# A change to a kernel

A Trainium2 kernel in raw Bass. Each change is traced through the code before it is run; then its result is given, and at the end why.

## The inputs

The reference program's inputs, by name, type and shape:

~~~text
x: float32 [64, 64, 1024]
cond_512: float32 [64, 128]
L0_cond_weights: float32 [4, 64, 64, 3]
L0_cond_biases: float32 [4, 64]
L0_cond_mod_w: float32 [4, 64, 128]
L0_cond_mod_b: float32 [4, 64]
L1_cond_weights: float32 [4, 64, 64, 3]
L1_cond_biases: float32 [4, 64]
L1_cond_mod_w: float32 [4, 64, 128]
L1_cond_mod_b: float32 [4, 64]
L2_cond_weights: float32 [4, 64, 64, 3]
L2_cond_biases: float32 [4, 64]
L2_cond_mod_w: float32 [4, 64, 128]
L2_cond_mod_b: float32 [4, 64]
L3_cond_weights: float32 [4, 64, 64, 3]
L3_cond_biases: float32 [4, 64]
L3_cond_mod_w: float32 [4, 64, 128]
L3_cond_mod_b: float32 [4, 64]
~~~

## The kernel

This version passes the check below. Parts that the changes do not touch are left out, as marked.

~~~python
from contextlib import ExitStack
import numpy as np
import concourse.bass as bass
from concourse import mybir
F32 = mybir.dt.float32
F32R = mybir.dt.float32r
ALU = mybir.AluOpType
ACT = mybir.ActivationFunctionType
IDENT = ACT.Identity
NB, C, L, SD = 64, 64, 1024, 128
NBLK, NLAY, K = 4, 4, 3
NL = NBLK * NLAY
SCALE = 1.0 / float(np.sqrt(C * K ** 2))
EPS = 1e-8
M = L // 2
XW = M + 1
ZPAD = 2
GS = 8
NG = NB // GS
NR = 3
QS = 4
STEPS = [(p % NG, p // NG) for p in range(NG * NBLK)]
NS = len(STEPS)
NN = NS * GS
NQ = NN // QS
V_LEAD, G_LEAD = 7, 4
V_LATE, G_LATE = {0: -3, 2: 1}, {1: 0}
NW = 2
FIRST_EDGES, EDGE_SLOT, EDGE_STEPS = 48, 4, (0, 3, 5, 7)
GATHER, APPLY = 1, 2
PARTS = (slice(2, 3), slice(0, 2), slice(3, 4))
NPART = len(PARTS)
BUILD = {36: 0, 40: 1}
BUILD_FIRST = {28: 0, 32: 1}
SQUARES, STYLE, DEMOD, NEWTON, TABLES, BIAS_U, BIAS_S, SPLIT_W, R_TAP0, R_TAP1, R_TAP2, SPLIT_R, RECIP = range(13)
SETUP_SLOTS = {16: (SQUARES, R_TAP0), 17: (STYLE,), 18: (DEMOD,), 19: (RECIP, R_TAP1), 20: (NEWTON,), 22: (R_TAP2,),
               23: (TABLES,), 24: (SPLIT_W,), 25: (BIAS_U, SPLIT_R), 26: (BIAS_S,)}
FIRST_BIAS = {8: BIAS_U, 10: BIAS_S}
OFF_MW, OFF_W1T, OFF_W2, OFF_WT, OFF_W1N, OFF_W0 = 0, 256, 448, 704, 1280, 1472
PACK = OFF_WT
WALL = OFF_W0 + 4 * C
YT, OT, ST = 0, 8 * C, 17 * C
NSET = 4 * C
TABS = NB + 2 * NL + 7 * K + 2 * 8 * K
SMALL = TABS + K * C
LT = {2: 0, 0: 1, 3: 2}
NJ = 7
RJ = slice(1, 6)
ALLBLUR = [1, 6, 15, 20, 15, 6, 1]
ZP, OP, VG, EP = 0, 2, 4, 6
def blur_table():
    t = np.zeros((2 * C, NJ * K), np.float32)
    for half in range(2):
        for j in range(NJ):
            for c in range(K):
                i = 2 * j - 8 - half + 4 + c
                if -6 <= 2 * j - 8 - half <= 2 and 0 <= i < 7:
                    t[half * C:(half + 1) * C, j * K + c] = ALLBLUR[i] / 32.0
    return t
# ... lines 60 to 76 left out
def build(nc, x, ends, pack, taps, w3in, small, sets, out):
    ctx = ExitStack()
    with ctx:
        def sb(name, shape, dt=F32):
            return ctx.enter_context(nc.sbuf_tensor(name, shape, dt))
        def sem(name):
            return ctx.enter_context(nc.semaphore(name))
        ps = ctx.enter_context(nc.psum_tensor("ps", [128, 8, 512], F32))
# ... lines 85 to 92 left out
        w2d = sb("w2d", [128, NW, 4, C], F32R)
        rh = sb("rh", [128, NW, NJ, C], F32R)
        rl = sb("rl", [128, NW, NJ, C], F32R)
        w2dl = sb("w2dl", [128, NW, 4, C], F32R)
        rd = sb("rd", [128, NW, NJ, C], F32R)
        rdl = sb("rdl", [128, NW, NJ, C], F32R)
        names = ["S0", "T1", "bz", "bx", "E1", "E2", "D3", "ub", "sbb", "c3"]
        tab = {n: sb(f"t_{n}", [128, NBLK, NB]) for n in names}
        Bk = sb("Bk", [128, NBLK + 1, NB])
        X = sb("X", [128, NR * GS, XW])
        xh = [sb(f"xh{i}", [128, XW + 1], F32R) for i in range(3)]
        xl = [sb(f"xl{i}", [128, XW + 1], F32R) for i in range(3)]
        zh = [sb(f"zh{i}", [128, M + 4], F32R) for i in range(2)]
        zl = [sb(f"zl{i}", [128, M + 4], F32R) for i in range(2)]
        w3q = sb("w3q", [128, 2, QS, C])
        w3h = sb("w3h", [128, 2, QS, C], F32R)
        w3l = sb("w3l", [128, QS, C], F32R)
        vf = sb("vf", [128, 3, QS, C])
        vh = sb("vh", [128, 4, QS, C], F32R)
        vl = sb("vl", [128, 2, QS, C], F32R)
        gp = sb("gp", [128, QS, 4, C])
        gh = [sb(f"gh{i}", [128, QS // 2, 8, C], F32R) for i in range(3)]
        gl = [sb(f"gl{i}", [128, QS // 2, 8, C], F32R) for i in range(3)]
        xr = sb("xr", [128, NB, 8])
        xe = sb("xe", [128, NB, 8])
        ze = sb("ze", [128, NB, 8])
        ye = sb("ye", [128, NB, 10])
        se = sb("se", [128, 8, NB])
        xo = sb("xo", [128, NB, 2])
        uq = sb("uq", [128, NB])
        oe = sb("oe", [128, NB, 2])
        en = sb("en", [128, 2, NB, 2])
        LC = NLAY * C
        scr = sb("scr", [128, LC * (K + 6) + 2 * NJ * C + 8 * C])
        def xcols(lo, n):
            return scr[:, lo:lo + n]
        wsq = xcols(0, LC * K)[0:C].rearrange("p (l t c) -> p l t c", l=NLAY, t=K)
        wsum = wsq[:, :, 0, :]
        ssq = xcols(LC * K, LC)[0:C].rearrange("p (l b) -> p l b", l=NLAY)
        sall, dall, var, tmp = (xcols(LC * K + (1 + i) * LC, LC).rearrange("p (l b) -> p l b", l=NLAY) for i in range(4))
        bv = xcols(LC * (K + 5), 3 * NB)[0:C].rearrange("p (i b) -> p i b", i=3)
        rf = [xcols(LC * (K + 6) + i * NJ * C, NJ * C).rearrange("p (j c) -> p j c", j=NJ) for i in range(2)]
        etmp = xcols(LC * (K + 6) + 2 * NJ * C, 8 * C).rearrange("p (j c) -> p j c", j=8)
        styleT = misc[:, 0:NB]
        vec = misc[:, NB:NB + 2 * NL]
        coef = misc[:, NB + 2 * NL:NB + 2 * NL + 7 * K]
        ecoef = misc[:, NB + 2 * NL + 7 * K:TABS].rearrange("p (i j t) -> p i j t", i=2, t=K)
        w2first = misc[0:C, TABS:SMALL].rearrange("p (t c) -> p t c", t=K)
        mwT = pk[:, :, OFF_MW:OFF_W1T].rearrange("p k (l c) -> p k l c", l=NLAY)
        w1T = pk[:, :, OFF_W1T:OFF_W2].rearrange("p k (t c) -> p k t c", t=K)
        w2f = pk[:, :, OFF_W2:OFF_WT].rearrange("p k (j c) -> p k j c", j=4)
        wT2 = pk[:, :, OFF_WT:OFF_W1N].rearrange("p k (l t c) -> p k l t c", l=3, t=K)
        wT = wT2[0:C]
        w1n = pk[:, :, OFF_W1N:OFF_W0].rearrange("p k (t c) -> p k t c", t=K)
        w0f = pk[:, :, OFF_W0:WALL].rearrange("p k (j c) -> p k j c", j=4)
        yt = pk[:, :, YT:YT + 8 * C].rearrange("p k (j c) -> p k j c", j=8)
        ot = pk[:, :, OT:OT + 8 * C].rearrange("p k (j c) -> p k j c", j=8)
        st_ = pk[:, :, ST:ST + NSET].rearrange("p k (j c) -> p k j c", j=4)
        s = {n: sem(f"s_{n}") for n in [
            "c_small", "w3in",
            "w2hi", "w0hi", "wl", "w2l", "w0l", "rf", "rhi", "rl", "rt", "rdd", "S0", "wsq", "w1t", "w2f", "wa", "w0f", "wb", "w3rest",
            "ws", "Sp", "sq", "Dp", "var", "rcp", "sqrt", "e2", "warm",
            "Sp2", "sall", "wsq2", "sq2", "Dp2", "Dp01",
            "bv1", "bp1", "bv2", "bp2", "tabs",
            "z0", "bx0",
            "xhi", "xlo", "conv0", "zhi", "zlo", "convg", "cglast", "xnew", "xlast", "olast",
            "xb", "oed", "ety", "eto",
            "w3q", "w3h", "w3l", "V", "vf", "vh", "vh2", "vl", "G", "gp0", "gp", "gh0", "ghs0", "glr0", "gl0", "gh", "ghs", "glr", "gl",
            "xend", "xr", "xg", "zE", "zv", "ze", "yE", "yv", "ye", "sE", "sv", "se", "oE", "ov", "en",
            "eap",
            "dve_set", "chp"]}
        s_pack = [sem(f"s_pack{k}") for k in range(NBLK)]
        s_taps = [sem(f"s_taps{k}") for k in range(NBLK)]
        s_sets = [sem(f"s_sets{k}") for k in range(NBLK)]
        NP = NR * GS // 2
        s_in = [sem(f"s_in{i}") for i in range(NP)]
        s_out = [sem(f"s_out{i}") for i in range(NP)]
        def where(n):
            st, i = divmod(n, GS)
            g, k = STEPS[st]
            return st, k, g * GS + i, n % (NR * GS)
        def pair_of(n):
            return n // 2 % NP, n // (NR * GS) + 1
        def applied(st):
            return max(0, st - NG + 1)
        def v_at(n):
            if n in V_LATE or n in V_LATE.values():
                return (V_LATE[n] + V_LEAD) // QS if n in V_LATE else None
            q, i = divmod(n + V_LEAD, QS)
            return q if i == 0 and 0 <= q < NQ else None
        def g_at(n):
            if n in G_LATE or n in G_LATE.values():
                return (G_LATE[n] + G_LEAD) // QS if n in G_LATE else None
            q, i = divmod(n + G_LEAD, QS)
            return q if i == 0 and 0 <= q < NQ else None
        def edge_at(n):
            for k in range(NBLK):
                i = n - k * NB - (EDGE_SLOT if k else FIRST_EDGES)
                if i in EDGE_STEPS:
                    return k, EDGE_STEPS.index(i)
            return None, None
        def ends_at(n):
            for k in range(NBLK):
                if n == (k * NB + GATHER if k else FIRST_EDGES - 3):
                    return k
            return None
        def finished_at(n):
            first = (NBLK - 1) * NB
            start = first + EDGE_SLOT + EDGE_STEPS[-1] + 1
            done, at = [], first
            for i in range(start, n + 1):
                done = list(range(at, min(at + 4, i - 1, NN)))
                at += len(done)
            return done
        def loads_at(n):
            last = (NBLK - 1) * NB + NR * GS
            for m in (n + 10, n + 13):
                if m % GS == 0 and NR * GS <= m < NN and (m >= last) == (m == n + 10):
                    return range(m, m + GS, 2)
            return ()
        def setup_at(n):
            k, i = n // NB + 1, n % NB
            return (k, SETUP_SLOTS.get(i, ())) if k < NBLK else (None, ())
        def build_at(n):
            k, i = n // NB, n % NB
            at = [(0, BUILD_FIRST[n])] if n in BUILD_FIRST else []
            return at + ([(k + 1, BUILD[i])] if i in BUILD and k + 1 < NBLK else [])
        def sets_at(n):
            k, i = n // NB, n % NB
            if n == max(BUILD_FIRST) + 1:
                return 0
            return k + 1 if i == max(BUILD) + 1 and k + 1 < NBLK else None
# ... lines 225 to 227 left out
            def load(n):
                p, use = pair_of(n)
                st, k, b, sl = where(n)
                if use > 1:
                    sp.wait_ge(s_out[p], 32 * (use - 1))
                    if where(n - NR * GS)[1] < NBLK - 1:
                        sp.wait_ge(s["xr"], st - NR + 1)
                if k >= 1:
                    q, made = pair_of(n - NB)
                    sp.wait_ge(s_out[q], 32 * made)
                src = out if k else x
                sp.dma_start(X[:, sl:sl + 2, :], src[b:b + 2].rearrange("b p m -> p b m")).then_inc(s_in[p], 16)
# ... lines 240 to 276 left out
                    sp.dma_start(xe[:, :, :], ends).then_inc(s["xend"], 16)
            for n in range(NN + 4):
                if n < NN and sets_at(n) is not None:
                    k = sets_at(n)
                    sp.wait_ge(s["eto"], k + 1)
                    sp.dma_start(pk[:, k, ST:ST + NSET], sets[k]).then_inc(s_sets[k], 16)
                if 1 <= n <= (NBLK - 1) * NB:
                    store(n - 1)
                for m in finished_at(n):
                    store(m)
                for m in loads_at(n):
                    load(m)
            for n in range(NN - NR * GS, NN, 2):
                p, use = pair_of(n)
                sp.wait_ge(s_out[p], 32 * use)
            sp.wait_ge(s["olast"], 16)
        @block.tensor
        def _(pe):
            fl = ps[:, EP:EP + 2, :].rearrange("p k n -> p (k n)")
            def twice(at, n, a, b, first=True, last=True):
                for h in range(2):
                    m = pe.matmul(fl[h * C:(h + 1) * C, at:at + n], a, b, start=first, stop=last, skip_group_check=True)
                return m
            def setup(k, stage):
                if stage == STYLE:
                    pe.wait_ge(s_pack[k], 16)
                    pe.wait_ge(s["bv2"], k)
                    if k >= 2:
                        pe.wait_ge(s["sv"], k)
                    for l in range(NLAY):
                        m = twice(l * NB, NB, mwT[:, k, l, :], styleT)
                    m.then_inc(s["Sp"], 1)
                elif stage == DEMOD:
                    pe.wait_ge(s["sq"], k + 1)
                    pe.wait_ge(s["ws"], k)
                    pe.wait_ge(s["tabs"], k)
                    if k >= 2:
                        pe.wait_ge(s["ov"], k)
                    for l in range(NLAY):
                        m = twice(512 + l * NB, NB, wsum[:, 3 if l == 1 else LT[l], :], ssq[:, l, :])
                    m.then_inc(s["Dp"], 1)
                elif stage == BIAS_U:
                    pe.wait_ge(s["bv1"], k + 1)
                    for t in range(K):
                        m = pe.matmul(fl[0:C, 0:NB], wT[:, k, LT[2], t, :], bv[:, 0, :],
                                      start=(t == 0), stop=(t == K - 1), skip_group_check=True)
                    if k >= 1:
                        for t in range(K):
                            m = twice(NB, NB, wT[:, k, LT[0], t, :], bv[:, 2, :], t == 0, t == K - 1)
                    m.then_inc(s["bp1"], 1)
                elif stage == BIAS_S:
                    pe.wait_ge(s["bv2"], k + 1)
                    for t in range(K):
                        m = twice(512, NB, wT[:, k, LT[3], t, :], bv[:, 1, :], t == 0, t == K - 1)
                    m.then_inc(s["bp2"], 1)
            def first_styles(layers):
                for l in layers:
                    m = twice(l * NB, NB, mwT[:, 0, l, :], styleT)
                return m
            def first_demod(layers):
                for l in layers:
                    for t in range(K):
                        m = twice(512 + l * NB, NB, wsq[:, 3 if l == 1 else LT[l], t, :], ssq[:, l, :], t == 0, t == K - 1)
                return m
            pe.wait_ge(s["c_small"], 16)
            pe.wait_ge(s_pack[0], 16)
            first_styles((2,)).then_inc(s["Sp2"], 1)
            pe.wait_ge(s["wsq2"], 1)
            pe.wait_ge(s["sq2"], 1)
            first_demod((2,)).then_inc(s["Dp2"], 1)
            first_styles((3, 1, 0)).then_inc(s["Sp"], 1)
            pe.wait_ge(s["wsq"], 1)
            pe.wait_ge(s["sq"], 1)
            first_demod((0, 1)).then_inc(s["Dp01"], 1)
            first_demod((3,)).then_inc(s["Dp"], 1)
            def add(out_ap, a, b, first=False, last=False):
                return pe.matmul(out_ap, a, b, start=first, stop=last, skip_group_check=True)
            def conv0(n):
                k, o = where(n)[1], ps[:, ZP + n % 2, :]
                ah, al, h, l = w0h[:, k % NW], w0l[:, k % NW], xh[n % 3], xl[n % 3]
                pe.wait_ge(s["xhi"], n + 1)
                if n >= 2:
                    pe.wait_ge(s["zlo"], n - 1)
                for d in range(2):
                    add(o, ah[:, 2 * d:2 * d + 2, :], h[:, d:d + M], first=(d == 0))
                if n % NB == 0:
                    pe.wait_ge(s["w0l"], k + 1)
                for d in range(2):
                    add(o, al[:, 2 * d:2 * d + 2, :], h[:, d:d + M])
                pe.wait_ge(s["xlo"], n + 1)
                for d in range(2):
                    m = add(o, ah[:, 2 * d:2 * d + 2, :], l[:, d:d + M], last=(d == 1))
                m.then_inc(s["conv0"], 1)
            def convg(n):
                q, i, b = n // QS, n % QS, n % 2
                o, h, l = ps[:, OP + b, :], gh[n // 2 % 3][:, b], gl[n // 2 % 3][:, b]
                taps_at = [(2 * j, slice(ZPAD + d, ZPAD + d + M)) for j, d in enumerate((1, 0, -1, -2))]
                if n == NN - 1:
                    pe.wait_ge(s["zlo"], n + 1)
                    pe.wait_ge(s["xnew"], n - 1)
                    for part, name in ((0, "cglast"), (M // 2, "convg")):
                        for j, d in enumerate((1, 0, -1, -2)):
                            c, to = slice(ZPAD + d + part, ZPAD + d + part + M // 2), ps[:, EP if part else OP + b, part:part + M // 2]
                            add(to, h[:, 2 * j:2 * j + 2, :], zh[b][:, c], first=(j == 0))
                            add(to, h[:, 2 * j:2 * j + 2, :], zl[b][:, c])
                            m = add(to, l[:, 2 * j:2 * j + 2, :], zh[b][:, c], last=(j == 3))
                        m.then_inc(s[name], 1)
                    return
                pe.wait_ge(s["zlo"], n + 1)
                if n == 0:
                    pe.wait_ge(s["ghs0"], 1)
                elif i % 2 == 0 or n == 1:
                    pe.wait_ge(s["ghs"], 2 * q + 1 + i // 2)
                if n >= 2:
                    pe.wait_ge(s["xnew"], n - 1)
                for j, c in taps_at:
                    add(o, h[:, j:j + 2, :], zh[b][:, c], first=(j == 0))
                    add(o, h[:, j:j + 2, :], zl[b][:, c])
                if n == 0:
                    pe.wait_ge(s["gl0"], 1)
                elif i % 2 == 0 or n == 1:
                    pe.wait_ge(s["gl"], 2 * q + 1 + i // 2)
                for j, c in taps_at:
                    m = add(o, l[:, j:j + 2, :], zh[b][:, c], last=(j == 6))
                m.then_inc(s["convg"], 1)
            def v_products(q):
                k = STEPS[q * QS // GS][1]
                wh, wl, wd, wdl = w2h[:, k % NW], w2l[:, k % NW], w2d[:, k % NW], w2dl[:, k % NW]
                a = ps[:, VG, :].rearrange("p (o s c) -> p o s c", o=2, s=QS)
                b = ps[:, VG + 1, 0:QS * C].rearrange("p (s c) -> p s c", s=QS)
                left, right = slice(0, 2), slice(2, 4)
                pe.wait_ge(s["w2l"], k + 1)
                if q >= 1:
                    pe.wait_ge(s["gp"], q)
                pe.wait_ge(s["w3h"], q + 1)
                add(a[:, 0], wh[:, left, :], w3h[:, 0], first=True)
                add(a[:, 0], wl[:, left, :], w3h[:, 0])
                add(a[:, 1], wh[:, right, :], w3h[:, 0])
# ... lines 415 to 419 left out
                add(a[:, 1], wd[:, left, :], w3h[:, 1])
                add(a[:, 1], wdl[:, left, :], w3h[:, 1], last=True)
                add(b, wd[:, right, :], w3h[:, 1], first=True)
                add(b, wdl[:, right, :], w3h[:, 1], last=True).then_inc(s["V"], 1)
            def g_pairs():
                for jw in range(NJ - 1):
                    for sg in range(4):
                        for o in range(3):
                            if 4 * sg - 2 * o - 6 == 2 * jw - 8:
                                sr = 3 - sg
                                yield jw, o, ps[:, VG + sr // 2, sr % 2 * QS * C:(sr % 2 + 1) * QS * C], sr // 2, o < 2 and (jw, sg) != (0, 0)
            def g_products(q):
                k = STEPS[q * QS // GS][1]
# ... lines 433 to 456 left out
            def edge(k, stage):
                started = min(NBLK, max(2, k + 1))
                if stage == 0:
                    pe.wait_ge(s["xg"], k + 1)
                    pe.wait_ge(s["bv2"], started)
                    o = ps[:, EP, 0:NB * 6].rearrange("p (s e c) -> p s e c", s=NB, e=2)
                    xv = xe[:, :, :].rearrange("p s (e c) -> p s e c", e=2)
                    for d in range(2):
                        m = pe.matmul(o, w0f[:, k, 2 * d:2 * d + 2, :], xv[:, :, :, d:d + 3], start=(d == 0), stop=(d == 1),
                                      skip_group_check=True)
                    m.then_inc(s["zE"], 1)
                elif stage == 1:
# ... lines 469 to 472 left out
                    for tile, ab, at in ((0, 0, 0), (2, 0, 1), (1, 1, 1), (3, 1, 2)):
                        o = ps[:, EP + 1, ab * NB * 4:(ab + 1) * NB * 4].rearrange("p (s e c) -> p s e c", s=NB, e=2)
                        m = pe.matmul(o, yt[:, k, 2 * tile:2 * tile + 2, :], zv[:, :, :, at:at + 2], start=(tile < 2),
                                      stop=(tile >= 2), skip_group_check=True)
                    m.then_inc(s["yE"], 1)
                elif stage == 2:
                    pe.wait_ge(s["ye"], k + 1)
                    pe.wait_ge(s_sets[k], 16)
                    o = ps[:, EP, 0:NB * 6].rearrange("p (s e c) -> p s e c", s=NB, e=2)
                    yv = ye[:, :, :].rearrange("p s (e c) -> p s e c", e=2)
                    for d in range(2):
                        m = pe.matmul(o, st_[:, k, 2 * d:2 * d + 2, :], yv[:, :, :, d + 1:d + 4], start=(d == 0),
                                      stop=(d == 1), skip_group_check=True)
                    m.then_inc(s["sE"], 1)
                else:
                    pe.wait_ge(s["se"], k + 1)
                    pe.wait_ge(s["eto"], k + 1)
                    o = ps[:, EP + 1, 0:NB * 2].rearrange("p (e s) -> p e s", e=2)
                    sv_ = se[:, :, :].rearrange("p (e c) s -> p e c s", e=2)
                    for tile in range(4):
                        m = pe.matmul(o, ot[:, k, 2 * tile:2 * tile + 2, :], sv_[:, :, tile, :], start=(tile == 0),
                                      stop=(tile == 3), skip_group_check=True)
                    m.then_inc(s["oE"], 1)
            v_products(0)
            conv0(0)
            g_products(0)
            conv0(1)
            pe.wait_ge(s["z0"], 1)
            for n in range(NN):
                if n == 0:
# ... lines 503 to 524 left out
        def _(act):
# ... lines 526 to 529 left out
            def squares(k):
                act.activation(wsq[:, 0:3], wT[:, k], ACT.Square)
                act.activation(wsq[:, 3], w1T[0:C, k], ACT.Square).then_inc(s["wsq"], 1)
            def w2hi(k):
                if k >= NW:
                    act.wait_ge(s["V"], (k - NW + 1) * NB // QS)
                act.activation(w2h[:, k % NW], w2f[:, k], ACT.Copy)
                for h in range(2):
                    ins = act.activation(w2d[h * C:(h + 1) * C, k % NW], w2f[0:C, k], ACT.Copy)
                ins.then_inc(s["w2hi"], 1)
            def w0hi(k):
                if k >= NW:
                    act.wait_ge(s["conv0"], (k - NW + 1) * NB)
                act.activation(w0h[:, k % NW], w0f[:, k], ACT.Copy).then_inc(s["w0hi"], 1)
            def rhi(k):
                act.wait_ge(s["rf"], k + 1)
                if k >= NW:
                    act.wait_ge(s["G"], (k - NW + 1) * NB // QS)
                return act.activation(rh[:, k % NW, RJ], rf[0][:, RJ], ACT.Copy)
            def rdouble(k):
                for h in range(2):
                    ins = act.activation(rd[h * C:(h + 1) * C, k % NW, RJ], rf[0][0:C, RJ], ACT.Copy)
                ins.then_inc(s["rhi"], 1)
            def w2lows():
                act.wait_ge(s["w2l"], 1)
                for h in range(2):
                    ins = act.activation(w2dl[h * C:(h + 1) * C, 0], w2l[0:C, 0].bitcast(F32), ACT.Copy)
                ins.then_inc(s["wl"], 1)
            def root(l, count):
                act.wait_ge(s["rcp"], count)
                act.activation(dall[:, l, :], tmp[:, l, :], ACT.Sqrt).then_inc(s["sqrt"], 1)
            def setup(k, stage):
# ... lines 562 to 573 left out
            def xhi(n):
                st, k, b, sl = where(n)
                act.wait_ge(s["S0"], k + 1)
                if k == 0:
                    p, use = pair_of(n)
                    act.wait_ge(s_in[p], 16 * use)
                else:
                    act.wait_ge(s["eap"], applied(st))
                if n >= 3:
                    act.wait_ge(s["conv0"], n - 2)
                act.activation(xh[n % 3][:, 0:XW], X[:, sl, :], ACT.Copy, scale=tab["S0"][:, k, b:b + 1]) \
                    .then_inc(s["xhi"], 1)
            def zhi(n):
                st, k, b, sl = where(n)
                act.wait_ge(s["conv0"], n + 1)
                if k:
                    act.wait_ge(s["bv2"], k + 1)
                else:
                    act.wait_ge(s["bx0"], 1)
                if n >= 2:
                    act.wait_ge(s["convg"], n - 1)
                act.activation(zh[n % 2][:, ZPAD:ZPAD + M], ps[:, ZP + n % 2, :], IDENT,
                               bias=tab["bx"][:, k, b:b + 1]).then_inc(s["zhi"], 1)
            def xb(n):
                st, k, b, sl = where(n)
                act.wait_ge(s["xlo"], n + 1)
                act.activation(X[:, sl, :], X[:, sl, :], IDENT, bias=Bk[:, NBLK, b:b + 1]).then_inc(s["xb"], 1)
            def w3hi(q):
                act.wait_ge(s["w3q"], q + 1)
                if q >= 1:
                    act.wait_ge(s["V"], q)
                act.activation(w3h[:, :, :, :], w3q[:, :, :, :], ACT.Copy).then_inc(s["w3h"], 1)
            def vhi(q):
                act.wait_ge(s["vf"], q + 1)
                if q >= 1:
                    act.wait_ge(s["G"], q)
                act.activation(vh[:, 0:2, :, :], vf[:, 0:2, :, :], ACT.Copy).then_inc(s["vh"], 1)
                act.activation(vh[0:C, 2:4, :, :], vf[0:C, 1:3, :, :], ACT.Copy).then_inc(s["vh2"], 1)
            def ghi(h):
                act.wait_ge(s["gp"], h // 2 + 1)
                if h >= 3:
                    act.wait_ge(s["convg"], 2 * (h - 2))
                src, dst = gp[:, 2 * (h % 2):2 * (h % 2) + 2, :, :], gh[h % 3]
                act.activation(dst[:, :, 0:8:2, :], src, ACT.Copy).then_inc(s["gh"], 1)
                act.activation(dst[C:128, :, 1:8:2, :], src[0:C], ACT.Copy)
                act.activation(dst[0:C, :, 1:6:2, :], src[C:128, :, 1:4, :], ACT.Copy).then_inc(s["ghs"], 1)
            def ghi_first(i):
                act.wait_ge(s["gp0"], i + 1)
                src, dst, of = gp[:, i], gh[0][:, i], "" if i else "0"
                act.activation(dst[:, 0:8:2, :], src, ACT.Copy).then_inc(s["gh" + of], 1)
                act.activation(dst[C:128, 1:8:2, :], src[0:C], ACT.Copy)
                act.activation(dst[0:C, 1:6:2, :], src[C:128, 1:4, :], ACT.Copy).then_inc(s["ghs" + of], 1)
# ... lines 626 to 629 left out
            act.wait_ge(s["Sp2"], 1)
            act.activation(ssq[:, 2, :], ps[0:C, EP, 2 * NB:3 * NB], ACT.Square, bias=vec[0:C, 2:3]).then_inc(s["sq2"], 1)
            act.wait_ge(s["wa"], 16)
            act.activation(wsq[:, 1:3], wT[:, 0, 1:3], ACT.Square)
# ... lines 634 to 684 left out
        def _(dve):
            chain = [0]
            def link(ins):
                chain[0] += 1
                ins.then_inc(s["dve_set"], 1)
                dve.wait_ge(s["dve_set"], chain[0])
            def bc(a, n):
                return a.unsqueeze(2).broadcast_to([a.shape[0], a.shape[1], n])
            fl = ps[:, EP:EP + 2, :].rearrange("p k n -> p (k n)")
            def recip(l, count):
                if count > NPART:
                    dve.wait_ge(s["var"], count - NPART)
                dve.reciprocal(tmp[:, l, :], var[:, l, :]).then_inc(s["rcp"], 1)
            def styles(k):
                dve.tensor_copy(tab["S0"][:, k, :], sall[:, 0, :]).then_inc(s["S0"], 1)
            def newton(l, count):
                dve.wait_ge(s["sqrt"], count)
                a, b, c = tmp[:, l, :], dall[:, l, :], var[:, l, :]
                link(dve.scalar_tensor_tensor(a, b, -0.5 * SCALE, b, ALU.mult, ALU.mult))
                link(dve.tensor_tensor(a, a, c, ALU.mult))
                link(dve.scalar_tensor_tensor(b, a, 1.5 * SCALE, b, ALU.add, ALU.mult))
            def rsum_last():
                dve.tensor_tensor(rf[0][:, RJ], rf[0][:, RJ], rf[1][:, RJ], ALU.add).then_inc(s["rf"], 1)
            def setup(k, stage):
                T = {n: t[:, k, :] for n, t in tab.items()}
                mb, bi = vec[:, 4 * k:4 * k + 4], [vec[:, NL + 4 * k + l:NL + 4 * k + l + 1] for l in range(NLAY)]
                def ch(a):
                    return a.broadcast_to([128, NB])
                if stage == SQUARES:
                    dve.wait_ge(s["wsq"], k + 1)
                    link(dve.tensor_tensor(wsum, wsq[:, :, 0, :], wsq[:, :, 1, :], ALU.add))
                    dve.tensor_tensor(wsum, wsum, wsq[:, :, 2, :], ALU.add).then_inc(s["ws"], 1)
                elif stage == STYLE:
                    dve.wait_ge(s["Sp"], k + 1)
                    link(dve.tensor_tensor(sall, fl[:, 0:4 * NB].rearrange("p (l b) -> p l b", l=NLAY), bc(mb, NB), ALU.add))
                    dve.tensor_tensor(ssq, sall[0:C], sall[0:C], ALU.mult).then_inc(s["sq"], 1)
                    styles(k)
                elif stage == DEMOD:
                    dve.wait_ge(s["Dp"], k + 1)
                    dve.tensor_scalar(var, fl[:, 512:512 + 4 * NB].rearrange("p (l b) -> p l b", l=NLAY),
                                      SCALE * SCALE, EPS, ALU.mult, ALU.add).then_inc(s["var"], 1)
                elif stage == RECIP:
                    recip(slice(0, NLAY), k + NPART)
                elif stage == NEWTON:
                    newton(slice(0, NLAY), k + NPART)
                    dve.tensor_tensor(T["E2"], sall[:, 3, :], dall[:, 2, :], ALU.mult).then_inc(s["e2"], 1)
                elif stage == TABLES:
                    link(dve.scalar_tensor_tensor(tmp[:, 0, :], var[:, 0, :], 1.0 / (SCALE * SCALE), dall[:, 0, :],
                                                  ALU.mult, ALU.mult))
                    dve.tensor_tensor(T["T1"], dall[:, 0, :], dall[:, 1, :], ALU.mult)
                    dve.tensor_tensor(T["E1"], sall[:, 2, :], sall[:, 1, :], ALU.mult)
                    link(dve.tensor_tensor(T["bz"], tmp[:, 0, :], ch(bi[0]), ALU.mult))
                    dve.tensor_copy(T["D3"], dall[:, 3, :])
                    link(dve.scalar_tensor_tensor(T["ub"], sall[:, 2, :], 2.0, ch(bi[1]), ALU.mult, ALU.mult))
                    dve.tensor_tensor(T["sbb"], sall[:, 3, :], ch(bi[2]), ALU.mult)
                    dve.tensor_tensor(bv[:, 2, :], sall[0:C, 0, :], Bk[0:C, k, :], ALU.mult)
                    dve.tensor_copy(bv[:, 0, :], T["ub"][0:C]).then_inc(s["bv1"], 1)
                elif stage in (R_TAP0, R_TAP1, R_TAP2):
                    t = stage - R_TAP0
                    w = w1T[:, k, t, :].unsqueeze(1).broadcast_to([128, 5, C])
                    link(dve.tensor_tensor(rf[min(t, 1)][:, RJ], w, bc(coef.rearrange("p (j t) -> p j t", t=K)[:, RJ, t], C),
                                           ALU.mult))
                    if t == 1:
                        link(dve.tensor_tensor(rf[0][:, RJ], rf[0][:, RJ], rf[1][:, RJ], ALU.add))
                    elif t == 2:
                        rsum_last()
                elif stage == SPLIT_W:
                    dve.wait_ge(s["w2hi"], k + 1)
                    dve.wait_ge(s["w0hi"], k + 1)
                    dve.tensor_tensor(w0l[:, k % NW], w0f[:, k], w0h[:, k % NW].bitcast(F32), ALU.subtract).then_inc(s["w0l"], 1)
                    dve.tensor_tensor(w2l[:, k % NW], w2f[:, k], w2h[:, k % NW].bitcast(F32), ALU.subtract).then_inc(s["w2l"], 1)
                    for h in range(2):
                        ins = dve.tensor_tensor(w2dl[h * C:(h + 1) * C, k % NW], w2f[0:C, k], w2h[0:C, k % NW].bitcast(F32), ALU.subtract)
                    ins.then_inc(s["wl"], 1)
                elif stage == SPLIT_R:
                    dve.wait_ge(s["rhi"], k + 1)
                    dve.tensor_tensor(rl[:, k % NW, RJ], rf[0][:, RJ], rh[:, k % NW, RJ].bitcast(F32), ALU.subtract).then_inc(s["rl"], 1)
                    for h in range(2):
                        ins = dve.tensor_tensor(rdl[h * C:(h + 1) * C, k % NW, RJ], rf[0][0:C, RJ],
                                                rh[0:C, k % NW, RJ].bitcast(F32), ALU.subtract)
                    ins.then_inc(s["rt"], 1)
                elif stage == BIAS_U:
                    dve.wait_ge(s["bp1"], k + 1)
                    if k >= 1:
                        dve.tensor_tensor(T["bx"], fl[:, NB:2 * NB], T["bz"], ALU.add)
                    link(dve.tensor_tensor(bv[:, 1, :], fl[0:C, 0:NB], T["E2"][0:C], ALU.mult))
                    dve.tensor_tensor(bv[:, 1, :], bv[:, 1, :], T["sbb"][0:C], ALU.add).then_inc(s["bv2"], 1)
                elif stage == BIAS_S:
                    dve.wait_ge(s["bp2"], k + 1)
                    link(dve.tensor_tensor(T["c3"], fl[:, 512:512 + NB], T["D3"], ALU.mult))
                    link(dve.tensor_tensor(beta, T["c3"], ch(bi[3]), ALU.add))
                    link(dve.tensor_scalar(T["c3"], T["c3"], -1.0, None, ALU.mult))
                    dve.tensor_tensor(Bk[:, k + 1, :], Bk[:, k, :], beta, ALU.add).then_inc(s["tabs"], 1)
            link(dve.memset(Bk[:, 0, :], 0.0))
            def xlo(n):
                st, k, b, sl = where(n)
                dve.wait_ge(s["xhi"], n + 1)
                dve.scalar_tensor_tensor(xl[n % 3][:, 0:XW], X[:, sl, :], tab["S0"][:, k, b:b + 1],
                                         xh[n % 3][:, 0:XW].bitcast(F32), ALU.mult, ALU.subtract).then_inc(s["xlo"], 1)
            def zlo(n):
                st, k, b, sl = where(n)
                dve.wait_ge(s["zhi"], n + 1)
                dve.scalar_tensor_tensor(zl[n % 2][:, ZPAD:ZPAD + M], ps[:, ZP + n % 2, :], tab["bx"][:, k, b:b + 1],
                                         zh[n % 2][:, ZPAD:ZPAD + M].bitcast(F32), ALU.add, ALU.subtract) \
                    .then_inc(s["zlo"], 1)
            def xnew(n):
                st, k, b, sl = where(n)
                dve.wait_ge(s["convg"], n + 1)
                if k == NBLK - 1:
                    dve.wait_ge(s["xb"], b + 1)
                dve.scalar_tensor_tensor(X[:, sl, 1:M], ps[:, OP + n % 2, 1:M], tab["D3"][:, k, b:b + 1], X[:, sl, 1:M],
                                         ALU.mult, ALU.add).then_inc(s["xnew"], 1)
            def xlast():
                n = NN - 1
                st, k, b, sl = where(n)
                dve.wait_ge(s["xb"], b + 1)
                for part, name in ((0, "cglast"), (1, "convg")):
                    dve.wait_ge(s[name], 1 if part == 0 else n + 1)
                    wide = slice(M // 2, M - 1) if part else slice(2, M // 2)
                    rows, edge = (slice(0, C), slice(M - 1, M)) if part else (slice(C, 128), slice(1, 2))
                    for r, c in ((slice(0, 128), wide), (rows, edge)):
                        ins = dve.scalar_tensor_tensor(X[r, sl, c], ps[r, EP if part else OP + n % 2, c], tab["D3"][r, k, b:b + 1], X[r, sl, c],
                                                       ALU.mult, ALU.add)
                    ins.then_inc(s["xlast"], 1)
            def vfull(q):
                st, k, b, sl = where(q * QS)
                dve.wait_ge(s["V"], q + 1)
                if q >= 1:
                    dve.wait_ge(s["vl"], q)
                e = tab["E1"][:, k, b:b + QS].unsqueeze(1).unsqueeze(3).broadcast_to([128, 3, QS, C])
                pv = ps[:, VG:VG + 2, :].rearrange("p k (o s c) -> p (k o) s c", s=QS, c=C)[:, 0:3]
                dve.tensor_tensor(vf[:, :, :, :], pv, e, ALU.mult).then_inc(s["vf"], 1)
            def vlo(q):
                hi = vh[:, :, :, :].bitcast(F32)
                dve.wait_ge(s["vh"], q + 1)
                dve.tensor_tensor(vl[:, :, :, :], vf[:, 0:2], hi[:, 0:2], ALU.subtract)
                dve.wait_ge(s["vh2"], q + 1)
                dve.tensor_tensor(vh[C:128, 2:4], vf[0:C, 1:3], hi[0:C, 2:4], ALU.subtract).then_inc(s["vl"], 1)
            def gscale(q, part=None):
                st, k, b, sl = where(q * QS)
                dve.wait_ge(s["G"], q + 1)
                if q >= 1:
                    dve.wait_ge(s["ghs"], 2 * q)
                pg = ps[:, VG:VG + 2, :].rearrange("p k (o s c) -> p s (k o) c", s=QS, c=C)
                t1 = tab["T1"][:, k, b:b + QS].unsqueeze(2).unsqueeze(3).broadcast_to([128, QS, 4, C])
                c = part or slice(0, QS)
                return dve.tensor_tensor(gp[:, c], pg[:, c], t1[:, c], ALU.mult)
            def glo(h):
                dve.wait_ge(s["gh"], h + 1)
                dst = gl[h % 3]
                dve.tensor_tensor(dst[:, :, 0:8:2, :], gp[:, 2 * (h % 2):2 * (h % 2) + 2, :, :],
                                  gh[h % 3][:, :, 0:8:2, :].bitcast(F32), ALU.subtract).then_inc(s["glr"], 1)
                dve.wait_ge(s["glr"], h + 1)
                dve.tensor_copy(dst[C:128, :, 1:8:2, :], dst[0:C, :, 0:8:2, :].bitcast(F32))
                dve.tensor_copy(dst[0:C, :, 1:6:2, :], dst[C:128, :, 2:8:2, :].bitcast(F32)).then_inc(s["gl"], 1)
            def edge(k, stage):
                def t(name, *shape):
                    a = tab[name][:, k, :]
                    for _ in shape:
                        a = a.unsqueeze(len(a.shape))
                    return a.broadcast_to([128, NB, *shape])
                if stage == 0:
                    dve.wait_ge(s["zE"], k + 1)
                    dve.tensor_tensor(ze[:, :, 1:7], ps[:, EP, 0:NB * 6].rearrange("p (s c) -> p s c", s=NB),
                                      t("bz", 6), ALU.add).then_inc(s["zv"], 1)
                elif stage == 1:
                    dve.wait_ge(s["yE"], k + 1)
                    for h in range(2):
                        r = slice(h * C, (h + 1) * C)
                        dve.tensor_tensor(ye[r, :, 1 + h:9 + h].rearrange("p s (q a) -> p s q a", a=2),
                                          ps[r, EP + 1, 0:NB * 8].rearrange("p (a s q) -> p s q a", a=2, s=NB),
                                          t("E1", 4, 2)[r], ALU.mult).then_inc(s["yv"], 1)
                elif stage == 2:
                    dve.wait_ge(s["sE"], k + 1)
                    e = tab["E2"][:, k, :].unsqueeze(1).broadcast_to([128, 6, NB])
                    dve.tensor_tensor(se[:, 1:7, :], ps[:, EP, 0:NB * 6].rearrange("p (s c) -> p c s", s=NB), e,
                                      ALU.mult).then_inc(s["sv"], 1)
                else:
                    dve.wait_ge(s["oE"], k + 1)
                    dve.tensor_tensor(oe[:, :, :], ps[:, EP + 1, 0:NB * 2].rearrange("p (e s) -> p s e", e=2),
                                      t("D3", 2), ALU.mult).then_inc(s["ov"], 1)
            def w3first():
                dve.wait_ge(s["w3in"], 16)
                e = tab["E2"][:, 0, 0:QS].unsqueeze(1).unsqueeze(3).broadcast_to([128, 2, QS, C])
                w = w3f[:, 0, :, :].unsqueeze(2).broadcast_to([128, 2, QS, C])
                dve.tensor_tensor(w3q[:, :, :, :], w, e, ALU.mult).then_inc(s["w3q"], 1)
            def w3first_low():
                dve.wait_ge(s["w3h"], 1)
                hi = w3h[:, :, :, :].bitcast(F32)
                dve.tensor_tensor(w3l[:, :, :], w3q[:, 0], hi[:, 0], ALU.subtract)
                dve.tensor_tensor(w3h[C:128, 1], w3q[C:128, 1], hi[C:128, 1], ALU.subtract).then_inc(s["w3l"], 1)
            def glo_first(i):
                of = "" if i else "0"
                dve.wait_ge(s["gh" + of], 1)
                src, hi, dst = gp[:, i], gh[0][:, i], gl[0][:, i]
                dve.tensor_tensor(dst[:, 0:8:2, :], src, hi[:, 0:8:2, :].bitcast(F32), ALU.subtract).then_inc(s["glr" + of], 1)
                dve.wait_ge(s["glr" + of], 1)
                dve.tensor_copy(dst[C:128, 1:8:2, :], dst[0:C, 0:8:2, :].bitcast(F32))
                dve.tensor_copy(dst[0:C, 1:6:2, :], dst[C:128, 2:8:2, :].bitcast(F32)).then_inc(s["gl" + of], 1)
            def first_var(layers):
                lo, hi = 512 + layers.start * NB, 512 + layers.stop * NB
                link(dve.tensor_scalar(var[:, layers, :], fl[:, lo:hi].rearrange("p (l b) -> p l b", b=NB),
                                       SCALE * SCALE, EPS, ALU.mult, ALU.add))
# ... lines 888 to 919 left out
            link(dve.scalar_tensor_tensor(tmp[:, 0, :], var[:, 0, :], 1.0 / (SCALE * SCALE), dall[:, 0, :], ALU.mult, ALU.mult))
            dve.tensor_tensor(T0["bx"], tmp[:, 0, :], bias0[0], ALU.mult).then_inc(s["bx0"], 1)
            dve.wait_ge(s["bx0"], 1)
            xlo(1)
            zlo(0)
            gscale(0, slice(0, 1)).then_inc(s["gp0"], 1)
            gscale(0, slice(1, 2)).then_inc(s["gp0"], 1)
            glo_first(0)
            gscale(0, slice(2, 4)).then_inc(s["gp"], 1)
            xlo(2)
            zlo(1)
            glo_first(1)
            vfull(1)
            first_var(PARTS[2])
            recip(PARTS[2], 3)
            vlo(1)
            newton(PARTS[2], 3)
            link(dve.tensor_copy(T0["D3"], dall[:, 3, :]))
            glo(1)
            xlo(3)
            zlo(2)
            xnew(0)
            gscale(1).then_inc(s["gp"], 1)
            xlo(4)
            link(dve.scalar_tensor_tensor(T0["ub"], sall[:, 2, :], 2.0, bias0[1], ALU.mult, ALU.mult))
            dve.tensor_tensor(T0["sbb"], sall[:, 3, :], bias0[2], ALU.mult)
            dve.tensor_copy(T0["bz"], T0["bx"])
            dve.tensor_copy(bv[:, 0, :], T0["ub"][0:C]).then_inc(s["bv1"], 1)
            for n in range(2, NN):
                if n + 3 < NN:
                    xlo(n + 3)
                xnew(n - 1)
                if n + 1 < NN:
                    zlo(n + 1)
                if v_at(n - 1) is not None:
                    vlo(v_at(n - 1))
                if edge_at(n)[0] is not None:
                    edge(*edge_at(n))
                k, stages = setup_at(n)
                for stage in stages:
                    setup(k, stage)
                if n in FIRST_BIAS:
                    setup(0, FIRST_BIAS[n])
                for half in range(2):
                    if n - 1 - half >= 0 and g_at(n - 1 - half) is not None:
                        glo(2 * g_at(n - 1 - half) + half)
                if v_at(n) is not None:
                    vfull(v_at(n))
                if g_at(n) is not None:
                    gscale(g_at(n)).then_inc(s["gp"], 1)
            xlast()
        @block.gpsimd
        def _(pool):
            counts, open_ = {"w3q": 1, "w3l": 1}, {}
            def sig(ins, name="chp", by=1):
                ins.then_inc(s[name], by)
                counts[name] = open_[name] = counts.get(name, 0) + by
            def fence():
                for name, n in open_.items():
                    pool.wait_ge(s[name], n)
                open_.clear()
            def link(ins):
                sig(ins)
                fence()
            def pads(a, cols):
                link(pool.memset(a[:, cols].bitcast(F32), 0.0))
            sig(pool.memset(uq[:, 0:GS], 0.0), "warm")
            for a in (zh[0], zh[1], zl[0], zl[1]):
                for cols in (slice(0, ZPAD), slice(ZPAD + M, ZPAD + M + 2)):
                    pads(a, cols)
            for a in gh + gl:
                link(pool.memset(a[0:C, :, 7, :].bitcast(F32), 0.0))
            sig(pool.memset(se[:, :, :], 0.0), "z0")
            for a in (rh, rl, rd, rdl):
                link(pool.memset(a[:, :, 0:NJ:NJ - 1, :].bitcast(F32), 0.0))
            pool.wait_ge(s["rhi"], 1)
            sig(pool.tensor_tensor(rl[:, 0, RJ], rf[0][:, RJ], rh[:, 0, RJ].bitcast(F32), ALU.subtract), "rl")
            pool.wait_ge(s["w0hi"], 1)
            sig(pool.tensor_tensor(w0l[:, 0], w0f[:, 0], w0h[:, 0].bitcast(F32), ALU.subtract), "w0l")
            def w3s(q):
                st, k, b, sl = where(q * QS)
                if k >= 1:
                    pool.wait_ge(s["e2"], k)
                    pool.wait_ge(s["w3rest"], 16)
                pool.wait_ge(s["w3l"], q)
                e = tab["E2"][:, k, b:b + QS].unsqueeze(1).unsqueeze(3).broadcast_to([128, 2, QS, C])
                w = w3f[:, k, :, :].unsqueeze(2).broadcast_to([128, 2, QS, C])
                sig(pool.tensor_tensor(w3q[:, :, :, :], w, e, ALU.mult), "w3q")
            def w3lo(q):
                pool.wait_ge(s["w3h"], q + 1)
                fence()
                hi = w3h[:, :, :, :].bitcast(F32)
                link(pool.tensor_tensor(w3h[C:128, 1], w3q[C:128, 1], hi[C:128, 1], ALU.subtract))
                sig(pool.tensor_tensor(w3l[:, :, :], w3q[:, 0], hi[:, 0], ALU.subtract), "w3l")
            def build(k, i):
                if i == 0:
                    if k == 0:
                        pool.wait_ge(s["wb"], 32)
                        pool.wait_ge(s["wa"], 16)
                    if k >= 1:
                        pool.wait_ge(s["rt"], k)
                    pool.wait_ge(s["rl"], k + 1)
                    pool.wait_ge(s["wl"], k + 1)
                    pool.wait_ge(s["w2l"], k + 1)
                    pool.wait_ge(s["bp2"], k + 1)
                dst, src = ((yt[:, k], w1n[:, k]), (ot[:, k], wT2[:, k, LT[3]]))[i]
                for t in range(K):
                    w = src[:, t, :].unsqueeze(1).broadcast_to([128, 8, C])
                    c = ecoef[:, i, :, t].unsqueeze(2).broadcast_to([128, 8, C])
                    link(pool.tensor_tensor(etmp if t else dst, w, c, ALU.mult))
                    if t:
                        sig(pool.tensor_tensor(dst, dst, etmp, ALU.add), ("ety", "eto")[i] if t == K - 1 else "chp")
                        fence()
            def per_sample(name, k, cols):
                return tab[name][:, k, :].unsqueeze(2).broadcast_to([128, NB, cols])
            def gather(st):
                g, k = STEPS[st]
                pool.wait_ge(s["xnew"], GS * (st + 1))
                xv = X[:, st % NR * GS:(st % NR + 1) * GS, :]
                sig(pool.tensor_copy(xr[:, g * GS:(g + 1) * GS, 0:4], xv[:, :, 0:4]))
                sig(pool.tensor_copy(xr[:, g * GS:(g + 1) * GS, 4:8], xv[:, :, M - 3:M + 1]), "xr")
                fence()
            def ends_ready(k):
                raw = xr if k else xe
                pool.wait_ge(s["tabs"], k + 1)
                if k == 0:
                    pool.wait_ge(s["xend"], 16)
                    for a in (ze, ye):
                        sig(pool.memset(a[:, :, :], 0.0))
                else:
                    pool.wait_ge(s["zE"], k)
                    sig(pool.tensor_copy(xr[0:C, :, 1:8:6], en[0:C, (k - 1) % 2]))
# ... lines 1052 to 1066 left out
            def edge_z(k):
                pool.wait_ge(s["zv"], k + 1)
                zf = ze[:, :, 1:7]
                sig(pool.tensor_tensor(zf, zf, per_sample("T1", k, 6), ALU.mult), "ze")
            def edge_y(k):
                for h in range(2):
                    pool.wait_ge(s["yv"], 2 * k + 1 + h)
                    yf = ye[h * C:(h + 1) * C, :, 1 + h:9 + h]
                    sig(pool.tensor_tensor(yf, yf, per_sample("ub", k, 8)[h * C:(h + 1) * C], ALU.add))
                fence()
                sig(pool.tensor_tensor(ye[0:C, :, 1], ye[0:C, :, 1], uq[0:C], ALU.add))
                sig(pool.tensor_tensor(ye[C:128, :, 9], ye[C:128, :, 9], uq[C:128], ALU.add), "ye")
                fence()
            def edge_s(k):
                pool.wait_ge(s["sv"], k + 1)
                sf = se[:, 1:7, :]
                sig(pool.tensor_tensor(sf, sf, tab["sbb"][:, k, :].unsqueeze(1).broadcast_to([128, 6, NB]), ALU.add), "se")
            def edge_o(k):
                pool.wait_ge(s["ov"], k + 1)
                fence()
                sig(pool.tensor_tensor(en[:, k % 2], oe[:, :, :], xo[:, :, :], ALU.add), "en")
                fence()
# ... lines 1089 to 1101 left out
            def finish(n):
                st, k, b, sl = where(n)
                if n < NN - 1:
                    pool.wait_ge(s["xnew"], n + 1)
                else:
                    pool.wait_ge(s["xb"], b + 1)
                ev = en[:, k % 2, b, :]
                fence()
                sig(pool.tensor_copy(X[C:128, sl, 0:M:M - 1], ev[C:128]))
                sig(pool.tensor_copy(X[0:C, sl, 1:M + 1:M - 1], ev[0:C]), "oed")
                fence()
            pool.wait_ge(s["bx0"], 1)
            w3s(1)
            w3lo(1)
# ... lines 1116 to 1138 left out
def kernel(**inputs):
# ... lines 1140 to 1143 left out
    def dram(name, a):
        a = np.ascontiguousarray(a)
        arrays[name] = a
        return nc.dram_tensor(name, a.shape, mybir.dt.from_np(a.dtype), kind="ExternalInput").ap()
# ... lines 1148 to 1191 left out
    out = nc.dram_tensor("out_x", (NB, 128, XW), F32, kind="ExternalOutput").ap()
# ... lines 1193 to 1201 left out
~~~

## The check

Each version is built for the chip and then run in the instruction-level simulator with its race detector on. The run must end, and the outputs must be finite and agree with the reference within bounds. A version can fail by a data race, a semaphore race, a deadlock, NaN or inf, wrong values, a read of memory that it has not written, or a refusal by the build. The simulator fills memory that was never written with NaN and refuses most reads of bytes that still belong to an earlier tile.

## Change 1, to the kernel above

~~~diff
--- before.py
+++ after.py
@@ -154,7 +154,7 @@
             "ws", "Sp", "sq", "Dp", "var", "rcp", "sqrt", "e2", "warm",
             "Sp2", "sall", "wsq2", "sq2", "Dp2", "Dp01",
             "bv1", "bp1", "bv2", "bp2", "tabs",
-            "z0", "bx0",
+            "z0", "bx0", "idle",
             "xhi", "xlo", "conv0", "zhi", "zlo", "convg", "cglast", "xnew", "xlast", "olast",
             "xb", "oed", "ety", "eto",
             "w3q", "w3h", "w3l", "V", "vf", "vh", "vh2", "vl", "G", "gp0", "gp", "gh0", "ghs0", "glr0", "gl0", "gh", "ghs", "glr", "gl",
@@ -338,13 +338,21 @@
                     for t in range(K):
                         m = twice(512 + l * NB, NB, wsq[:, 3 if l == 1 else LT[l], t, :], ssq[:, l, :], t == 0, t == K - 1)
                 return m
+            def idle_products(count):
+                for _ in range(count):
+                    pe.matmul(ps[:, OP + 1, 0:256], zl[1][:, 0:128], zl[1][:, 0:256], start=True, stop=True,
+                              skip_group_check=True)
+            pe.wait_ge(s["idle"], 1)
+            idle_products(13)
             pe.wait_ge(s["c_small"], 16)
             pe.wait_ge(s_pack[0], 16)
             first_styles((2,)).then_inc(s["Sp2"], 1)
+            idle_products(3)
             pe.wait_ge(s["wsq2"], 1)
             pe.wait_ge(s["sq2"], 1)
             first_demod((2,)).then_inc(s["Dp2"], 1)
             first_styles((3, 1, 0)).then_inc(s["Sp"], 1)
+            idle_products(8)
             pe.wait_ge(s["wsq"], 1)
             pe.wait_ge(s["sq"], 1)
             first_demod((0, 1)).then_inc(s["Dp01"], 1)
@@ -775,6 +783,7 @@
                     link(dve.tensor_tensor(beta, T["c3"], ch(bi[3]), ALU.add))
                     link(dve.tensor_scalar(T["c3"], T["c3"], -1.0, None, ALU.mult))
                     dve.tensor_tensor(Bk[:, k + 1, :], Bk[:, k, :], beta, ALU.add).then_inc(s["tabs"], 1)
+            dve.memset(zl[1][:, 0:256].bitcast(F32), 0.0).then_inc(s["idle"], 1)
             link(dve.memset(Bk[:, 0, :], 0.0))
             def xlo(n):
                 st, k, b, sl = where(n)
@@ -984,6 +993,7 @@
             def pads(a, cols):
                 link(pool.memset(a[:, cols].bitcast(F32), 0.0))
             sig(pool.memset(uq[:, 0:GS], 0.0), "warm")
+            pool.wait_ge(s["idle"], 1)
             for a in (zh[0], zh[1], zl[0], zl[1]):
                 for cols in (slice(0, ZPAD), slice(ZPAD + M, ZPAD + M + 2)):
                     pads(a, cols)
~~~

### Trace

1. The hunks, in order.
- Semaphore list: adds `idle`.
- Tensor block: `idle_products(count)` writes `ps[:, OP + 1, 0:256]`, PSUM bank 3, reading `zl[1][:, 0:128]` and `zl[1][:, 0:256]`. It comes after `pe.wait_ge(s["idle"], 1)` with 13 products, after `first_styles((2,))` with 3, and after `first_styles((3, 1, 0))` with 8.
- Vector block: `dve.memset(zl[1][:, 0:256].bitcast(F32), 0.0).then_inc(s["idle"], 1)`, placed before the `Bk` memset.
- Gpsimd block: `pool.wait_ge(s["idle"], 1)` between the `uq` memset and the pads.

2. Semaphore. `idle` has one increment, by DVE, and two waits for 1, by PE and Pool. Nothing printed clears it. Nothing else in the printed lines names it, so neither wait can be met by another increment. The named list holds roughly a hundred entries, plus 12 per-block ones and 2 * NP = 24 for loads and stores, which stays below the 256 on the core, of which some are reserved.

3. Can the new waits hang? The DVE memset follows only definitions and waits on nothing. PE and Pool both depend on it alone. No cycle arises.

4. Operand legality. `zl[1]` is `[128, 516]` F32R, so 0:256 lies inside it. The stationary operand has 128 columns, the moving one 256, and the output is 128 partitions by 256 fp32, 1 KiB inside the 2 KiB bank 3. The memset goes through `bitcast(F32)`, the form that `pads` uses. All 256 columns are written before PE reads them, so no unwritten bytes are read.

5. Bank 3. Does an idle product disturb a partial sum or another engine? The early styles and demod write `fl`, banks 6 and 7. Bank 3 is OP + 1, first used for results by `convg(1)`, whose first `add` has `first=True`. That comes later on PE, and matmuls complete in program order. DVE reads bank 3 in `xnew(1)` only after `convg` reaches 2. The Trainium skill (PSUM page) clears bits only within the written bank and quadrants, so banks 6 and 7 keep theirs. The values are 0 * 0, finite. This closes.

6. Later writer of `zl[1]` on DVE. `zlo(1)` writes columns 2 to 513. It waits for `zhi` 2, `zhi(1)` waits for `conv0` 2, and `conv0(1)` is issued on PE after all 24 idle products. With matmuls completing in order, those reads are finished by then. `zl[0]` is not read by the new products.

7. Pool writer of `zl[1]`. The loop is `for a in (zh[0], zh[1], zl[0], zl[1])` with `cols` equal to `slice(0, 2)` and then `slice(514, 516)`. The trips are:
- `zh[0]`: 0:2, 514:516, `chp` 1 and 2.
- `zh[1]`: `chp` 3 and 4.
- `zl[0]`: `chp` 5 and 6.
- `zl[1]`: 0:2 is the seventh memset, `chp` 7; 514:516 is the eighth.
Against the DVE memset of `zl[1][:, 0:256]`, the seventh write overlaps in columns 0 and 1. The added `pool.wait_ge(s["idle"], 1)` orders it after that memset, so this write-after-write closes.

8. The same seventh write against PE: do the idle products read columns 0 and 1? Yes, both `zl[1][:, 0:128]` and `zl[1][:, 0:256]` start at column 0. What orders the Pool write with those reads? PE starts at `idle` 1 and Pool proceeds at the same `idle` 1. Pool's subsequent waits up to the seventh memset are only `fence()` on `chp` and `warm`, its own semaphores. The products carry no `then_inc`. PE waits on neither `chp` nor `z0` before them; its wait for `z0` comes after `g_products(0)` and `conv0(1)`, later than all 24 products. Thus neither "write before reads" nor "reads before write" holds.

9. Could timing separate them? The first batch is 13 products of 256 columns; at the cold rate of about N / 1.2 ns this is some 213 ns each if fp32r streams one column per cycle, nearly 3 µs in all. Pool needs only six tiny fenced memsets before the overlapping one. The two can easily coincide, and in any case no semaphore separates them. Equal values of zero keep the result right but do not provide an order.

10. Remaining place: the second and third batches have the same reads. Their surrounding waits, `wsq2`, `sq2`, `c_small` and `s_pack[0]`, are met by ACT or DMA work that precedes on other paths. `wsq2`'s increment and parts of the DVE startup are left out, but those waits cannot order the first batch, which depends on `idle` alone.

11. Forecast. Values, banks and progress hold up. The one fault is structural on every schedule: Pool's memset of `zl[1][:, 0:2]` and PE's reads of those columns in the first 13 products both hang from `idle` 1 and are unordered. A race detector should report a data race on SBUF at startup.

Verdict before the run: it fails with a data race (chance of passing: 6 in 100).

### Result

The version failed with a data race.

~~~text
RaceCondition: Single-core race (core 0)
WRITE(zl1) without proper synchronization with prior op READ(zl1) which is PE instruction #13, but this WRITE is only synchronized with PE instructions through #0.
Prior Instruction I-1058 :  PE Matmult out=[dt.float32@ps_set+1536:[[4096, 128], [1, 256]]] in=[dt.float32r@zl1_set:[[516, 128], [1, 256]], dt.float32r@zl1_set:[[516, 128], [1, 128]]] start_tensor_calc=True stop_tensor_calc=True tile_size=(128, 128) tile_position=(0, 0) 
Current Instruction I-16723 :  PL Memset wait:S[s_chp]>=6 out=[dt.float32@zl1_set:[[516, 128], [1, 2]]] mode=Const constant=0  update:S[s_chp]++1
~~~

## Trying a fix

Step 8 found it: PE instruction #13, the last of the first 13 products, reads zl1; Pool's WRITE, waiting only for s_chp 6, clears columns 0:2, synchronized through PE #0. The reads need columns disjoint from both pads, covering all three batches without another wait.

~~~diff
--- before.py
+++ after.py
@@ -341,5 +341,5 @@
             def idle_products(count):
                 for _ in range(count):
-                    pe.matmul(ps[:, OP + 1, 0:256], zl[1][:, 0:128], zl[1][:, 0:256], start=True, stop=True,
+                    pe.matmul(ps[:, OP + 1, 0:256], zl[1][:, ZPAD:ZPAD + 128], zl[1][:, ZPAD:ZPAD + 256], start=True, stop=True,
                               skip_group_check=True)
             pe.wait_ge(s["idle"], 1)
@@ -784,5 +784,5 @@
                     link(dve.tensor_scalar(T["c3"], T["c3"], -1.0, None, ALU.mult))
                     dve.tensor_tensor(Bk[:, k + 1, :], Bk[:, k, :], beta, ALU.add).then_inc(s["tabs"], 1)
-            dve.memset(zl[1][:, 0:256].bitcast(F32), 0.0).then_inc(s["idle"], 1)
+            dve.memset(zl[1][:, ZPAD:ZPAD + 256].bitcast(F32), 0.0).then_inc(s["idle"], 1)
             link(dve.memset(Bk[:, 0, :], 0.0))
             def xlo(n):
~~~

The memset and all products now use columns 2:258, while Pool writes 0:2 and 514:516, so no bytes are shared. The 8-byte start is aligned for 4-byte elements, and every column read is written before idle reaches 1. zlo(1) still follows the reads through conv0 and zhi. No semaphore or space is added. A hidden fault in a left-out line is the remaining, small risk. Chance of passing: 93 in 100.

The patched version passed the check.

The run confirms that, with the shared columns gone, the detector accepts the startup; the patched version was not run on a chip. The patch cures the fault and keeps all 24 products and their places. It adds no order, but the change's `pool.wait_ge(s["idle"], 1)` remains although Pool's pads no longer meet the cleared columns, so it could be dropped.

## Why change 1 failed

The deciding rule comes from the message and the code: overlapping accesses on two engines, at least one of them a write, need a semaphore path between them, and a shared release alone gives none. Before the change no product read `zl[1]` at startup, and PE waited for `z0`, raised after the pads, before its loop.

On a chip only the checker would object. Pool stores zeros over zeros already placed by the ordered DVE memset, and the products land in bank 3, which `convg(1)` restarts with `first=True`. That harmlessness is read from the code, not run.

The trace in hindsight. The trace's forecast was right. Steps 7 and 8 decided it, and both hold. The `ps_set+1536` in the message agrees with bank 3 of 512 words. The semaphore total recounts to 94 named, 12 per-block and 24 for pairs, 130 in all. Step 10 leans on partly left-out startup lines but carries no weight, since the first batch alone fails. The patched version bears out the steps on bank 3 and on PE's wait for `idle`, in the simulator only; it keeps Pool's wait, which its disjoint columns no longer need, so the run does not test that one.

To carry over. When filler matmuls borrow a buffer before its real use, compare their exact columns with every other engine's startup writes to it, pads included; two engines released by the same semaphore value are not ordered with each other by that release.
